# A change to a kernel

A Trainium2 kernel in raw Bass. Each change is traced through the code before it is run; then its result is given, and at the end why.

## The inputs

The reference program's inputs, by name, type and shape:

~~~text
x: float32 [3125, 256]
src: int32 [50000]
dst: int32 [50000]
L0_gnn_W: float32 [256, 256]
L0_gnn_att_src: float32 [8, 32]
L0_gnn_att_dst: float32 [8, 32]
L0_gnn_bias: float32 [256]
L0_gnn_gamma: float32 [256]
L0_gnn_beta: float32 [256]
L0_ffn_router_w: float32 [8, 256]
L0_ffn_w1: float32 [8, 682, 256]
L0_ffn_w2: float32 [8, 256, 682]
L0_ffn_w3: float32 [8, 682, 256]
L1_gnn_W: float32 [256, 256]
L1_gnn_b: float32 [256]
L1_ffn_W_fx: float32 [256, 512]
L1_ffn_b_fx: float32 [512]
L1_ffn_W_x: float32 [256, 512]
L1_ffn_b_x: float32 [512]
L1_ffn_W_slice: float32 [64, 64]
L1_ffn_b_slice: float32 [64]
L1_ffn_W_q: float32 [64, 64]
L1_ffn_W_k: float32 [64, 64]
L1_ffn_W_v: float32 [64, 64]
L1_ffn_W_out: float32 [512, 256]
L1_ffn_b_out: float32 [256]
L1_ffn_temperature: float32 [1, 8, 1, 1]
~~~

## The kernel

This version passes the check below. Parts that the changes do not touch are left out, as marked.

~~~python
from contextlib import ExitStack
import numpy as np
import concourse.bass as bass
from concourse import mybir
F32 = mybir.dt.float32
F32R = mybir.dt.float32r
I32 = mybir.dt.int32
U32 = mybir.dt.uint32
ALU = mybir.AluOpType
ACT = mybir.ActivationFunctionType
AX = mybir.AxisListType.X
N, C, E = 3125, 256, 50000
P, NT = 125, 25
TB = 5
H, D = 8, 32
EP = 128
ET = 392
SB = 14
# ... lines 19 to 26 left out
class Steps:
    def __init__(self, sem):
        self.sem, self.n, self.turn = sem, 0, None
    def __call__(self, eng, ins):
        ins.then_inc(self.sem, 1)
        self.n += 1
        eng.wait_ge(self.sem, self.n if self.turn is None else self.turn * self.k + self.n)
    def loop(self, turn, k):
        self.turn, self.k, self.first = turn, k, self.n
    def end(self, turns):
        assert self.n - self.first == self.k, (self.n - self.first, self.k)
        self.n, self.turn = self.first + self.k * turns, None
class Kernel:
# ... lines 40 to 43 left out
    def sb(self, name, shape, dt=F32, ctx=None):
        return (ctx or self.ctx).enter_context(self.nc.sbuf_tensor(name, shape, dt))
    def sem(self, name):
        s = self.nc.semaphore(name)
        if self.opened is None:
            return self.ctx.enter_context(s)
        self.opened.append(self.layer.enter_context(s))
        return self.opened[-1]
    def gather_sem(self, name):
        return self.ctx.enter_context(self.nc.semaphore(name))
# ... lines 54 to 63 left out
    def dram(self, name, shape, dt=F32):
        return self.nc.dram_tensor(name, shape, dt, kind=SCRATCH).ap()
SCRATCH = "Internal"
def setup(k):
    k.ps = [k.ctx.enter_context(k.nc.psum_tensor(f"bank{i}", [128, 512], F32)) for i in range(8)]
    k.ident = k.sb("ident", [128, 128])
    k.ones = k.sb("ones", [128, 128])
    k.res = k.sb("res", [P, NT, C])
# ... lines 72 to 74 left out
    k.node = k.sb("node", [P, NT])
    k.deg = k.sb("deg", [P, NT])
    k.main_row = k.sb("main_row", [P, NT], I32)
    k.chain_row = k.sb("chain_row", [P, NT], I32)
    k.start_row = k.sb("start_row", [P, NT], I32)
    k.src_e = k.sb("src_e", [EP, ET], I32)
# ... lines 81 to 83 left out
    k.joins = k.sb("joins", [128, ET])
    k.cont_q = k.sb("cont_q", [Q, J * EP])
    k.tile_dst = k.sb("tile_dst", [Q, J], I32)
    k.xh_tab = k.dram("xh_tab", [N, XW])
    k.adst_tab = k.dram("adst_tab", [N, H])
    k.adst_edge = k.dram("adst_edge", [ET * EP, H])
    k.gate = k.sb("gate", [P, 2, NT])
# ... lines 91 to 97 stand in the diff
    k.chains = k.dram("chains", [ET + 1, RW])
def tile_of(a, t):
    return a[:, bass.ds(t, 1), :].rearrange("p a c -> p (a c)")
def first_phase(k):
    nc, st = k.nc, k.steps
    ctx = ExitStack()
    with ctx:
        sb = lambda n, s, d=F32: k.sb(n, s, d, ctx)
        srcq_i, dstq_i = sb("srcq_i", [Q, J * EP], I32), sb("dstq_i", [Q, J * EP], I32)
# ... lines 107 to 111 left out
        before = sb("before", [P, NT])
        tile = sb("tile", [P, NT])
        tile_i = sb("tile_i", [P, NT], I32)
        window = sb("window", [P, NT, EP])
        start, end, last = sb("start", [P, NT]), sb("end", [P, NT]), sb("last", [P, NT])
        last_i, has, t0, t1 = sb("last_i", [P, NT], I32), sb("has", [P, NT]), sb("t0", [P, NT]), sb("t1", [P, NT])
# ... lines 118 to 125 left out
        mark = sb("mark", [1, 1])
# ... lines 127 to 133 left out
        x_in = k.sem("x_in")
# ... lines 135 to 141 left out
        windows_in = k.gather_sem("windows_in")
# ... lines 143 to 149 left out
        def _(sp):
# ... lines 151 to 160 left out
            sp.dma_start(k.start_tab[0:N].rearrange("(p t) -> p t", p=P), start[:, :]).then_inc(starts_out, 16)
            sp.dma_start(k.start_tab[N:N + 1].rearrange("(a b) -> a b", a=1), total[:, :]).then_inc(starts_out, 16)
            sp.wait_ge(starts_out, 32)
            sp.dma_start(end[:, :], k.start_tab[1:N + 1].rearrange("(p t) -> p t", p=P)).then_inc(ends_in, 16)
# ... lines 165 to 167 left out
        def _(act):
            act.dma_start(w[:, :, 0:C], k.a["L0_gnn_W"].rearrange("(a p) c -> p a c", p=128)).then_inc(w_in, 16)
            for i, name in enumerate(("L0_gnn_att_src", "L0_gnn_att_dst")):
                act.dma_start(att[:, i, :], k.a[name].rearrange("(a h) d -> a (h d)", a=1).to_broadcast([128, C])).then_inc(att_in, 16)
            act.dma_start(k.res[:, :, :], k.a["x"].rearrange("(p t) c -> p t c", p=P)).then_inc(x_in, 16)
            norm_roots(k, act, deviations, roots)
            act.sem_inc(xt_made, TB)
            with act.Fori(0, NT // TB) as i:
# ... lines 176 to 183 left out
        def _(pool):
            me = st["pool"]
            nc.gpsimd.memset(srcq_i[:, :], 0).then_inc(padded, 1)
            nc.gpsimd.memset(dstq_i[:, :], N).then_inc(padded, 1)
# ... lines 188 to 192 left out
            nc.gpsimd.iota(k.node[:, :], pattern=[[1, NT]], base=0, channel_multiplier=NT,
# ... lines 194 to 196 left out
            for t in range(NT):
                pool.indirect_dma_start(out=window[:, t, :], out_offset=None, in_=k.dst_pad.rearrange("(a b) -> a b", b=EP),
                                        in_offset=bass.IndirectOffsetOnAxis(ap=tile_i[:, t:t + 1], axis=0)).then_inc(windows_in, 16)
        @block.tensor
        def _(pe):
# ... lines 202 to 209 left out
            nc.tensor.matmul(k.ps[4][:, 0:ET], k.ident[:, 0:1].to_broadcast([128, 128]), k.dst_e[:, :], start=True, stop=True).then_inc(turned, 1)
            nc.tensor.matmul(k.ps[5][:, 0:ET], k.ident[:, EP - 1:EP].to_broadcast([128, 128]), k.dst_e[:, :], start=True, stop=True).then_inc(turned, 1)
            pe.sem_inc(xt_turned, TB)
            pe.sem_inc(projected, TB)
# ... lines 214 to 230 left out
        def _(dve):
# ... lines 232 to 242 left out
            for b, t in enumerate((k.dst_e, k.src_e, k.fwd_e, k.bwd_e)):
# ... lines 244 to 246 left out
                if b == 0:
                    dve.sem_inc(ends_b, 1)
# ... lines 249 to 251 left out
            dve.sem_inc(banks_read, 1)
# ... lines 253 to 261 left out
            dve.sem_inc(taken, TB)
# ... lines 263 to 267 left out
            dve.sem_inc(w_ready, 1)
            dve.wait_ge(x_in, 16)
            norm_stats(k, dve, deviations, roots)
            def norm_body(i):
                for s in range(TB):
# ... lines 273 to 276 left out
                    v.tensor_tensor(tile_of(k.res, t), tile_of(k.res, t), xn[:, s, :], ALU.add).then_inc(xn_made, 1)
# ... lines 278 to 322 left out
    v, me = k.nc.vector, k.steps["dve"]
# ... lines 324 to 337 left out
def spread_phase(k):
    nc, st = k.nc, k.steps
    ctx = ExitStack()
    with ctx:
        sb = lambda n, s, d=F32: k.sb(n, s, d, ctx)
# ... lines 343 to 345 left out
        firsts_in = k.gather_sem("firsts_in")
        starts_out, sparse_in = k.gather_sem("node_starts_out"), k.sem("sparse_in")
# ... lines 348 to 355 left out
        def _(pool):
            for t in range(NT):
                pool.indirect_dma_start(out=k.adst_edge, out_offset=bass.IndirectOffsetOnAxis(ap=k.start_row[:, t:t + 1], axis=0),
                                        in_=k.xh[:, t, XW:RW], in_offset=None, bounds_check=NO_ROW - 1, oob_is_err=False).then_inc(starts_out, 16)
            for j in range(J):
                pool.indirect_dma_start(out=firsts[:, j, :], out_offset=None, in_=k.adst_tab,
                                        in_offset=bass.IndirectOffsetOnAxis(ap=k.tile_dst[:, j:j + 1], axis=0)).then_inc(firsts_in, 16)
            for t in range(SB):
                pool.indirect_dma_start(out=k.slots[0][0][:, t, :], out_offset=None, in_=k.xh_tab,
                                        in_offset=bass.IndirectOffsetOnAxis(ap=k.src_e[:, t:t + 1], axis=0)).then_inc(k.slots[0][1], 16)
# ... lines 366 to 387 left out
R = 4
def rows_slots(k, name, width, slots, ctx):
    return [(k.sb(f"{name}_rows{s}", [EP, SB, width], F32, ctx), k.gather_sem(f"{name}_rows_in{s}")) for s in slots]
def edge_phase(k, name, table, weighted, here):
# ... lines 392 to 396 left out
    rows, rows_in = zip(*k.slots)
    with ctx:
        sb = lambda n, s, d=F32: k.sb(f"{name}_{n}", s, d, ctx)
        sem = lambda n: k.sem(f"{name}_{n}")
        ix = [sb(f"ix{s}", [EP, SB], I32) for s in range(R)]
# ... lines 402 to 410 left out
        ix_made, issuing = sem("ix_made"), sem("issuing")
# ... lines 412 to 418 left out
        def _(sp):
            out_rows = k.parts[0:ET * EP, 0:out_w].rearrange("(b t e) c -> e b t c", t=SB, e=EP)
            dst_rows = k.dst_pad.rearrange("(b e) -> b e", b=NB)
            sp.sem_inc(outs_free, 2)
            def load(b, s, guarded=True):
                if guarded:
                    sp.wait_ge(same_made, b)
                sp.dma_start(dstb[s][:, :], dst_rows[bass.ds(b, 1), :].to_broadcast([EP, SB * EP])).then_inc(dstb_in[s], 16)
            def store(b, s, turn):
# ... lines 428 to 430 left out
                sp.dma_start(out_rows[:, bass.ds(b, 1), :, :].rearrange("e b t c -> e (b t) c"), outs[s][:, :, :]).then_inc(outs_out[s], 16)
                sp.wait_ge(outs_out[s], 16 * turn + 16)
                sp.sem_inc(outs_free, 1)
# ... lines 434 to 443 left out
        def _(pool):
            def gather(b, s):
                pool.wait_ge(sums, b * SB + SB)
                nc.gpsimd.tensor_copy(ix[s][:, :], k.src_e[:, bass.ds(b * SB, SB)]).then_inc(ix_made, 1)
                pool.wait_ge(ix_made, b + 1 - here)
                pool.sem_inc(issuing, 1)
                for t in range(SB):
                    pool.indirect_dma_start(out=rows[s][:, t, :], out_offset=None, in_=table,
                                            in_offset=bass.IndirectOffsetOnAxis(ap=ix[s][:, t:t + 1], axis=0)).then_inc(rows_in[s], 16)
# ... lines 453 to 458 left out
        def _(dve):
            v, me = nc.vector, st["dve"]
            dve.sem_inc(same_made, 1)
            with dve.Fori(0, NB // R) as i:
                if weighted:
                    me.loop(i, 2 * R)
                for s in range(R):
# ... lines 466 to 468 left out
                    v.tensor_tensor(same[s % 2][:, :, :], dstb[s % 2][:, :].rearrange("p (t e) -> p t e", t=SB),
                                    k.dst_e[:, bass.ds(b * SB, SB)].rearrange("p (t a) -> p t a", a=1).to_broadcast([EP, SB, EP]),
                                    ALU.is_equal).then_inc(same_made, 1)
# ... lines 472 to 493 left out
        def _(pe):
            pe.sem_inc(sums, R * SB)
# ... lines 496 to 517 left out
        def _(act):
            act.sem_inc(taken, BK)
            act.sem_inc(weights_made, 1)
            with act.Fori(0, NB // R) as i:
                for s in range(R):
                    b = i * R + s
                    act.wait_ge(outs_free, b + 1)
                    if weighted:
# ... lines 526 to 530 left out
                        nc.scalar.activation(rows[s][:, :, C:C + H], shifted[:, :, :], ACT.Exp).then_inc(weights_made, 1)
# ... lines 532 to 534 left out
def gather_rows(pool, into, table, row, rows_in):
    for t in range(NT):
        pool.indirect_dma_start(out=into[:, t, :], out_offset=None, in_=table,
                                in_offset=bass.IndirectOffsetOnAxis(ap=row[:, t:t + 1], axis=0)).then_inc(rows_in, 16)
def chain_phase(k, name, weighted):
# ... lines 540 to 542 left out
    with ctx:
        sb = lambda n, s, d=F32: k.sb(f"{name}c_{n}", s, d, ctx)
        sem = lambda n: k.sem(f"{name}c_{n}")
# ... lines 546 to 570 left out
        def _(pool):
            if weighted:
# ... lines 573 to 575 left out
                pool.sem_inc(dummies, 1)
# ... lines 577 to 617 left out
        def _(dve):
# ... lines 619 to 652 left out
            dve.sem_inc(rows_made, 1)
def gat_node_phase(k):
# ... lines 655 to 657 left out
    with ctx:
        sb = lambda n, s, d=F32: k.sb(f"gn_{n}", s, d, ctx)
        sem = lambda n: k.sem(f"gn_{n}")
# ... lines 661 to 668 left out
        chains_in = k.gather_sem("gn_chains_in")
# ... lines 670 to 674 left out
        def _(sp):
            for i, name in enumerate(("L0_gnn_bias", "L0_gnn_gamma", "L0_gnn_beta")):
                sp.dma_start(rowv[:, i, :], k.a[name].rearrange("(a c) -> a c", a=1).to_broadcast([P, C])).then_inc(vecs_in, 16)
        @block.gpsimd
        def _(pool):
# ... lines 680 to 682 left out
            for i in range(BODIES):
                tiles = slice(i * TB, (i + 1) * TB)
                node = k.xh[:, tiles, 0:C]
                heads = node.rearrange("p t (h d) -> p t h d", h=H)
                st["pool"](pool, nc.gpsimd.tensor_tensor(heads, heads, wt[:, 2, tiles, :].rearrange("p t (h a) -> p t h a", a=1).to_broadcast([P, TB, H, D]), ALU.mult))
                nc.gpsimd.tensor_tensor(node, node, rowv[:, 0:1, :].to_broadcast([P, TB, C]), ALU.add).then_inc(own_made, 1)
# ... lines 689 to 706 left out
        def _(dve):
# ... lines 708 to 725 left out
            dve.sem_inc(weights_made, 1)
# ... lines 727 to 738 left out
            me(dve, v.tensor_tensor(k.res[:, :, :], k.res[:, :, :], rowv[:, 2:3, :].to_broadcast([P, NT, C]), ALU.add))
            dve.wait_ge(summed, 1)
            me(dve, v.tensor_scalar(mean[:, :], k.ps[0][0:P, 0:C], 1.0 / N, None, ALU.mult))
            def over(row):
                return row.rearrange("p (a c) -> p a c", a=1).to_broadcast([P, TB, C])
# ... lines 744 to 747 left out
            v.tensor_scalar(var[:, :], k.ps[1][0:P, 0:C], 1.0 / N, EPS, ALU.mult, ALU.add).then_inc(dev, 1)
# ... lines 749 to 751 left out
            for i in range(BODIES):
# ... lines 753 to 755 left out
                m = v.tensor_tensor(k.res[:, tiles, :], k.res[:, tiles, :], feat, ALU.add)
            me(dve, m)
class Turning:
# ... lines 759 to 764 left out
    def on_tensor(self, pe, multiply):
        pe.sem_inc(self.turned, TB)
        pe.sem_inc(self.multiplied, TB)
        with pe.Fori(0, NT // TB) as i:
# ... lines 769 to 778 left out
    def on_scalar(self, act):
        act.sem_inc(self.kept, TB)
        with act.Fori(0, NT // TB) as i:
# ... lines 782 to 785 left out
    def on_vector(self, dve, fill, take, steps=0, after=None):
        me, bodies = self.k.steps["dve"], NT // TB
# ... lines 788 to 799 left out
        dve.sem_inc(self.taken, TB)
        fill_body(0)
        with dve.Fori(0, bodies - 1) as i:
# ... lines 803 to 807 left out
def normed(k, out, t):
    return k.nc.vector.tensor_scalar(out, tile_of(k.res, t), k.mv[:, bass.ds(t, 1), 0:1].rearrange("p a c -> p (a c)"),
                                     k.rstd[:, bass.ds(t, 1)], ALU.subtract, ALU.mult)
NE, HID = 8, 682
M = 128
NI = (2 * N + NE * (M - 1)) // M
HB = (0, HID // 4 * 2 + 2, HID)
HW = HB[1]
def router_phase(k):
    nc, st = k.nc, k.steps
    ctx = ExitStack()
    with ctx:
        sb = lambda n, s, d=F32: k.sb(f"r_{n}", s, d, ctx)
        sem = lambda n: k.sem(f"r_{n}")
# ... lines 822 to 825 left out
        oh = sb("oh", [P, 2, NT, NE])
        both, tot, inc, slot = (sb(n, [P, NT, NE]) for n in ("both", "tot", "inc", "slot"))
        expert, item, lane = sb("expert", [P, NE]), sb("item", [P, NI]), sb("lane", [P, M])
        peak, idx, den = sb("peak", [P, NT]), sb("idx", [P, NT]), sb("den", [P, NT])
        tiles, tiles_i, ends, begins = sb("tiles", [P, NE]), sb("tiles_i", [P, NE], I32), sb("ends", [P, NE]), sb("begins", [P, NE])
        pos, hi, lo = sb("pos", [P, 2, NT]), sb("hi", [P, 2, NT]), sb("lo", [P, 2, NT])
        hi_i = sb("hi_i", [P, 2, NT], I32)
        before = sb("before", [P, P])
# ... lines 834 to 839 stand in the diff
        block = ctx.enter_context(nc.Block())
        @block.sync
        def _(sp):
            sp.dma_start(rw[:, :], k.a["L0_ffn_router_w"]).then_inc(rw_in, 16)
            sp.dma_start(k.x1_tab.rearrange("(p t) c -> p t c", p=P), k.res[:, :, :]).then_inc(xn_out, 16)
            sp.wait_ge(logits_done, 1)
            sp.dma_start(k.xn_tab.rearrange("(p t) c -> p t c", p=P), xn1[:, :, :]).then_inc(xn_out, 16)
            sp.wait_ge(xn_out, 32)
        @block.gpsimd
        def _(pool):
            me = st["pool"]
            nc.gpsimd.iota(expert[:, :], pattern=[[1, NE]], base=0, channel_multiplier=0, allow_small_or_imprecise_dtypes=True)
            nc.gpsimd.iota(item[:, :], pattern=[[1, NI]], base=0, channel_multiplier=0, allow_small_or_imprecise_dtypes=True)
            nc.gpsimd.iota(lane[:, :], pattern=[[1, M]], base=0, channel_multiplier=0, allow_small_or_imprecise_dtypes=True)
# ... lines 854 to 857 left out
        def _(pe):
# ... lines 859 to 874 left out
            for j in range(2 * NT):
                m = nc.tensor.matmul(k.ps[2][:, 0:NI], at_lane[:, j, :], at_item[:, j, :], start=(j == 0), stop=(j == 2 * NT - 1))
# ... lines 877 to 884 left out
        def _(dve):
            v, me = nc.vector, st["dve"]
            def wide(a):
                return a[:, :].rearrange("p (t a) -> p t a", a=1).to_broadcast([P, NT, NE])
            def long(a):
                return a[:, :].rearrange("p (a e) -> p a e", a=1).to_broadcast([P, NT, NE])
# ... lines 891 to 900 left out
            dve.sem_inc(logits_done, 1)
# ... lines 902 to 909 left out
            me(dve, v.tensor_scalar(tiles[:, :], expert[:, :], -float(NE), None, ALU.add))
            for j in range(2):
                me(dve, v.tensor_reduce(k.gate[:, j, :], rest[:, :, :], AX, ALU.max))
                me(dve, v.tensor_tensor(hit[:, :, :], rest[:, :, :], wide(k.gate[:, j, :]), ALU.is_equal))
                me(dve, v.tensor_tensor(cand[:, :, :], hit[:, :, :], long(tiles), ALU.mult))
                me(dve, v.tensor_reduce(idx[:, :], cand[:, :, :], AX, ALU.min))
                me(dve, v.tensor_scalar(idx[:, :], idx[:, :], float(NE), None, ALU.add))
                me(dve, v.tensor_tensor(oh[:, j, :, :], wide(idx), long(expert), ALU.is_equal))
# ... lines 918 to 920 left out
            dve.sem_inc(chosen, 1)
            me(dve, v.scalar_tensor_tensor(out=den[:, :], in0=k.gate[:, 0, :], scalar=1e-9, in1=k.gate[:, 1, :], op0=ALU.add, op1=ALU.add))
            me(dve, v.reciprocal(den[:, :], den[:, :]))
            for j in range(2):
                v.tensor_tensor(k.gate[:, j, :], k.gate[:, j, :], den[:, :], ALU.mult)
# ... lines 926 to 930 left out
            me(dve, v.tensor_scalar(tiles[:, :], inc[:, NT - 1, :], float(M - 1), None, ALU.add))
            me(dve, v.tensor_copy(tiles_i[:, :], tiles[:, :]))
            me(dve, v.tensor_single_scalar(tiles_i[:, :], tiles_i[:, :], 7, ALU.logical_shift_right))
# ... lines 934 to 936 left out
            me(dve, v.tensor_scalar(begins[:, :], begins[:, :], float(M), None, ALU.mult))
# ... lines 938 to 942 left out
                me(dve, v.tensor_reduce(pos[:, j, :], cand[:, :, :], AX, ALU.add))
            me(dve, v.tensor_copy(k.place[:, :, :], pos[:, :, :]))
            me(dve, v.tensor_single_scalar(hi_i[:, :, :], k.place[:, :, :], 7, ALU.logical_shift_right))
            me(dve, v.tensor_copy(hi[:, :, :], hi_i[:, :, :]))
            me(dve, v.scalar_tensor_tensor(out=lo[:, :, :], in0=hi[:, :, :], scalar=-float(M), in1=pos[:, :, :], op0=ALU.mult, op1=ALU.add))
            v.tensor_tensor(at_lane[:, :, :], lane[:, :].rearrange("p (a m) -> p a m", a=1).to_broadcast([P, 2 * NT, M]),
                            lo[:, :, :].rearrange("p j (t a) -> p (j t) a", a=1).to_broadcast([P, 2 * NT, M]), ALU.is_equal)
# ... lines 950 to 957 stand in the diff
                                    ends[:, :].rearrange("p (a e) -> p a e", a=1).to_broadcast([P, NI, NE]), ALU.is_ge))
# ... lines 959 to 965 stand in the diff
    HH = HB[a + 1] - HB[a]
    BLOCKS = [(b, min(128, HH - 128 * b)) for b in range(-(-HH // 128))]
    with ctx:
        sb = lambda n, s, d=F32: k.sb(f"w{a}_{n}", s, d, ctx)
        sem = lambda n: k.sem(f"w{a}_{n}")
        raw = [[sb(f"raw{m}{s}", [128, 3, C] if m < 2 else [128, 2, HH]) for s in range(2)] for m in range(3)]
        come = [[sem(f"come{m}{s}") for s in range(2)] for m in range(3)]
# ... lines 973 to 975 left out
        def groups():
            for e in range(NE):
# ... lines 978 to 982 left out
                for blocks in (BLOCKS[0:2], BLOCKS[2:3]):
                    rows, b0 = blocks[0][1], blocks[0][0]
                    ins = [(raw[2][s][:, c, b * 128:b * 128 + n], (b - b0) * C + c * 128, 128) for b, n in blocks for c in range(2)]
                    yield e, 2, rows, ins, [t[0:rows, b0:b0 + len(blocks), e, :] for t in k.w2]
        def bank(n, rows, dst):
            if len(dst.shape) == 2:
                return k.ps[n % 8][0:rows, 0:HH]
            return k.ps[n % 8][0:rows, 0:dst.shape[1] * C].rearrange("p (b c) -> p b c", c=C)
# ... lines 991 to 1005 left out
        def _(pe):
            for n, (e, m, rows, ins, dst) in enumerate(groups()):
# ... lines 1008 to 1010 left out
                for x, at, w in ins:
                    t = nc.tensor.transpose(k.ps[n % 8][0:rows, at:at + w], x, k.ident[0:x.shape[0], 0:x.shape[0]])
                t.then_inc(turned, 1)
        @block.scalar
        def _(act):
            for n, (e, m, rows, ins, dst) in enumerate(groups()):
                act.wait_ge(turned, n + 1)
                nc.scalar.copy(dst[0], bank(n, rows, dst[0])).then_inc(high_made, 1)
        @block.vector
        def _(dve):
            for n, (e, m, rows, ins, dst) in enumerate(groups()):
                dve.wait_ge(high_made, n + 1)
                nc.vector.tensor_tensor(dst[1], bank(n, rows, dst[0]), dst[0], ALU.subtract).then_inc(low_made, 1)
def experts_phase(k, a):
    nc = k.nc
    ctx = ExitStack()
    HH = HB[a + 1] - HB[a]
    BLOCKS = [(b, min(128, HH - 128 * b)) for b in range(-(-HH // 128))]
    X = 4
# ... lines 1030 to 1036 stand in the diff
        h = [sb(f"h{s}", [M, HH]) for s in range(2)]
        ht = [[sb(f"ht{part}{s}", [128, 3, M], F32R) for part in ("high", "low")] for s in range(2)]
        y = [sb(f"y{s}", [M, C]) for s in range(2)]
# ... lines 1040 to 1046 stand in the diff
        TURN, UP, GATE, TH, DOWN = k.ps[0], k.ps[1:3], k.ps[3:5], k.ps[5], k.ps[6:8]
        PRODUCTS = ((0, 0), (0, 1), (1, 0))
        FULL = 2 * M
# ... lines 1050 to 1072 stand in the diff
                    for s in range(2):
                        store(i * 2 + s, s, i)
                        sp.sem_inc(y_free, 1)
            else:
                for s in range(2):
                    load(s, s)
                with sp.Fori(0, NI // 2 - 1) as i:
                    for s in range(2):
                        store(i * 2 + s, s, i)
                        load(i * 2 + s + 2, s)
                for s in range(2):
                    store(NI - 2 + s, s, NI // 2 - 1)
        def steps(eng, start, item, finish):
# ... lines 1086 to 1088 left out
            with eng.Fori(1, NI // X - 1) as j:
                for s in range(X):
                    item(j * X + s, s, j, True)
            for s in range(X):
                item(NI - X + s, s, NI // X - 1, s < X - 2)
            finish()
        @block.tensor
        def _(pe):
            pe.sem_inc(x_turned, X)
            pe.sem_inc(h_turned, 2)
            pe.sem_inc(up, 2)
            pe.sem_inc(down, 2)
            def expert(i):
                return pe.value_load(k.item_expert[0:1, bass.ds(i, 1)], min_val=0, max_val=NE - 1)
            experts = [None] * X
            def turn_x(i, s, turn):
                pe.wait_ge(x_in[s], 16 * turn + 16)
                pe.wait_ge(x_kept, i + 1)
                for c in range(2):
                    m = nc.tensor.transpose(TURN[:, c * M:(c + 1) * M], x[s][:, c * 128:(c + 1) * 128], k.ident[:, :])
                m.then_inc(x_turned, 1)
            def go_up(i, s, e):
                pe.wait_ge(x_kept, i + 2)
                pe.wait_ge(h_made, i + 1)
                for bank, w in ((UP[s], k.w1), (GATE[s], k.w3)):
                    n = 0
                    for c in range(2):
                        for px, pw in PRODUCTS:
                            m = nc.tensor.matmul(bank[:, 0:HH], xt[s][px][:, c, :], w[pw][:, c, bass.ds(e, 1), 0:HH].rearrange("p a h -> p (a h)"),
# ... lines 1118 to 1120 left out
            def turn_h(i, s):
                pe.wait_ge(h_made, i + 3)
                pe.wait_ge(h_kept, i + 1)
                for b, n in BLOCKS:
                    m = nc.tensor.transpose(TH[0:n, b * M:(b + 1) * M], h[s][:, b * 128:b * 128 + n], k.ident[:, :])
                m.then_inc(h_turned, 1)
            def go_down(i, s, e):
                pe.wait_ge(h_kept, i + 2)
                pe.wait_ge(y_kept, i + 1)
                j = 0
                for b, n in BLOCKS:
                    for ph, pw in PRODUCTS:
                        m = nc.tensor.matmul(DOWN[s][:, 0:C], ht[s][ph][0:n, b, :], k.w2[pw][0:n, b, bass.ds(e, 1), :].rearrange("p a c -> p (a c)"),
# ... lines 1134 to 1145 left out
            def item(i, x_slot, turn, more):
# ... lines 1147 to 1150 left out
                if more:
                    turn_x(i + 2, (x_slot + 2) % X, turn + (x_slot + 2) // X)
                turn_h(i - 1, 1 - s)
                go_down(i - 2, s, before)
            def finish():
                turn_h(NI - 1, 1)
                go_down(NI - 2, 0, experts[X - 2])
                go_down(NI - 1, 1, experts[X - 1])
            steps(pe, start, item, finish)
        def keep_y(eng, i, s, pair):
            eng.wait_ge(down, i + 3)
            if a == 0:
                eng.wait_ge(y_free, i + 1)
                nc.scalar.copy(y[s][:, :], DOWN[s][:, 0:C]).then_inc(y_kept, 1)
            else:
                eng.wait_ge(y_in[s], 16 * pair)
                nc.vector.tensor_tensor(y[s][:, :], y[s][:, :], DOWN[s][:, 0:C], ALU.add).then_inc(y_kept, 1)
        @block.scalar
        def _(act):
            if a == 0:
                act.sem_inc(y_kept, 2)
            def keep_x(i, s):
                act.wait_ge(x_turned, i + 1 + X)
                act.wait_ge(up, i + 1)
                nc.scalar.copy(xt[s][0][:, :, :].rearrange("p a m -> p (a m)"), TURN[:, 0:2 * M]).then_inc(x_high, 1)
# ... lines 1176 to 1179 left out
            def keep_h(i, s):
# ... lines 1181 to 1183 left out
                nc.scalar.copy(ht[s][0][0:TAIL, 2, :], TH[0:TAIL, FULL:FULL + M]).then_inc(h_high, 1)
# ... lines 1185 to 1192 left out
            def item(i, x_slot, turn, more):
# ... lines 1194 to 1198 left out
                if a == 0:
                    keep_y(act, i - 2, s, turn * (X // 2) + x_slot // 2)
            def finish():
                keep_h(NI - 1, 1)
                if a == 0:
                    keep_y(act, NI - 2, 0, NI // 2)
                    keep_y(act, NI - 1, 1, NI // 2)
            steps(act, start, item, finish)
        @block.vector
        def _(dve):
            v = nc.vector
            dve.sem_inc(h_made, 2)
            dve.sem_inc(x_kept, 1)
            dve.sem_inc(h_kept, 1)
            if a == 1:
                dve.sem_inc(y_kept, 2)
            def low_x(i, s):
                dve.wait_ge(x_high, i + 1)
                v.tensor_tensor(xt[s][1][:, :, :].rearrange("p a m -> p (a m)"), TURN[:, 0:2 * M], xt[s][0][:, :, :].rearrange("p a m -> p (a m)"), ALU.subtract).then_inc(x_kept, 1)
            def gate(i, s):
# ... lines 1219 to 1221 left out
            def low_h(i, s):
                dve.wait_ge(h_high, i + 1)
                v.tensor_tensor(ht[s][1][:, 0:2, :].rearrange("p b m -> p (b m)"), TH[:, 0:FULL], ht[s][0][:, 0:2, :].rearrange("p b m -> p (b m)"), ALU.subtract)
                v.tensor_tensor(ht[s][1][0:TAIL, 2, :], TH[0:TAIL, FULL:FULL + M], ht[s][0][0:TAIL, 2, :], ALU.subtract).then_inc(h_kept, 1)
            def start():
                low_x(0, 0)
                low_x(1, 1)
                gate(0, 0)
                low_x(2, 0)
                gate(1, 1)
                low_x(3, 1)
                low_h(0, 0)
            def item(i, x_slot, turn, more):
                s = x_slot % 2
                gate(i, s)
# ... lines 1237 to 1239 left out
                if a == 1:
                    keep_y(dve, i - 2, s, turn * (X // 2) + x_slot // 2)
            def finish():
                low_h(NI - 1, 1)
                if a == 1:
                    keep_y(dve, NI - 2, 0, NI // 2)
                    keep_y(dve, NI - 1, 1, NI // 2)
            steps(dve, start, item, finish)
def combine_phase(k):
    nc, st = k.nc, k.steps
    ctx = ExitStack()
    GROUPS = NT // TB
# ... lines 1252 to 1258 stand in the diff
        ys_in = [k.gather_sem(f"c_ys_in{g}") for g in range(GROUPS)]
        block = ctx.enter_context(nc.Block())
# ... lines 1261 to 1266 stand in the diff
                sp.dma_start(t[:, :, :], k.a[name].rearrange("(a p) c -> p a c", p=128)).then_inc(wx_in, 16)
            sp.dma_start(att["b_fx"][:, :], k.a["L1_ffn_b_fx"].rearrange("(a c) -> a c", a=1)).then_inc(small_in, 16)
            with nc.allow_non_contiguous_dma(reason="512 single values"):
                sp.dma_start(att["b_x"][:, :], k.a["L1_ffn_b_x"].rearrange("(a p) -> p a", p=128)).then_inc(small_in, 16)
            sp.dma_start(att["b_slice"][:, :, :], k.a["L1_ffn_b_slice"].rearrange("(a b c) -> a b c", a=1, b=1).to_broadcast([1, H, HD])).then_inc(small_in, 16)
            sp.dma_start(att["temp"][:, :], k.a["L1_ffn_temperature"].rearrange("a h b c -> a (h b c)")).then_inc(small_in, 16)
            sp.dma_start(att["temp_b"][:, :], k.a["L1_ffn_temperature"].rearrange("a h b c -> a (h b c)").to_broadcast([128, H])).then_inc(small_in, 16)
            sp.dma_start(att["b_out"][:, :], k.a["L1_ffn_b_out"].rearrange("(a c) -> a c", a=1).to_broadcast([P, C])).then_inc(bout_in, 16)
            sp.wait_ge(squares0, 1)
            for i, name in enumerate(("L1_ffn_W_slice", "L1_ffn_W_q", "L1_ffn_W_k", "L1_ffn_W_v")):
                for d in range(2):
                    sp.dma_start(att["square"][64 * d:64 * d + 64, i, 64 * d:64 * d + 64], k.a[name]).then_inc(squares_in, 16)
            table = k.xn_tab.rearrange("(p t) c -> p t c", p=P)
            for g in range(GROUPS):
                sp.wait_ge(normed_s, (g + 1) * TB)
                sp.dma_start(table[:, g * TB:(g + 1) * TB, :], xn[:, g * TB:(g + 1) * TB, :]).then_inc(out_done, 16)
            sp.wait_ge(out_done, 16 * GROUPS)
# ... lines 1284 to 1293 stand in the diff
        @block.vector
        def _(dve):
# ... lines 1296 to 1305 stand in the diff
            norm_factors(k, dve, deviations, roots)
            with dve.Fori(0, NT) as t:
                normed(k, tile_of(xn, t), t).then_inc(normed_s, 1)
HD = 64
NP = H * HD // 128
HG = H * HD
def gnn_node_phase(k):
    nc, st = k.nc, k.steps
    ctx = ExitStack()
    with ctx:
        sb = lambda n, s, d=F32: k.sb(f"n_{n}", s, d, ctx)
        sem = lambda n: k.sem(f"n_{n}")
# ... lines 1318 to 1329 left out
        chains_in = k.gather_sem("n_chains_in")
        block = ctx.enter_context(nc.Block())
        @block.sync
        def _(sp):
            sp.dma_start(w[:, :, :], k.a["L1_gnn_W"].rearrange("(a p) c -> p a c", p=128)).then_inc(w_in, 16)
            sp.dma_start(bias[:, :], k.a["L1_gnn_b"].rearrange("(a c) -> a c", a=1).to_broadcast([P, C])).then_inc(bias_in, 16)
# ... lines 1336 to 1378 left out
        def _(dve):
# ... lines 1380 to 1384 left out
            with dve.Fori(0, NT) as t:
                v.scalar_tensor_tensor(out=tile_of(k.res, t), in0=bias[:, :], scalar=part[:, bass.ds(t, 1)], in1=tile_of(k.res, t), op0=ALU.mult, op1=ALU.add)
# ... lines 1387 to 1399 left out
            v.tensor_tensor(r, r, temp[:, :].rearrange("p (h a) -> p h a", a=1).to_broadcast([1, H, HD]), ALU.mult).then_inc(prep, 1)
            for c in range(2):
                v.tensor_tensor(w_comb[:, c, :].rearrange("p (h g) -> p h g", h=H), k.ps[4 + c][:, :].rearrange("p (h g) -> p h g", h=H),
                                temp_b[:, :].rearrange("p (h a) -> p h a", a=1).to_broadcast([128, H, HD]), ALU.mult).then_inc(prep, 1)
# ... lines 1404 to 1415 left out
def attention_phase(k):
    nc, st = k.nc, k.steps
    ctx = ExitStack()
    with ctx:
        sb = lambda n, s, d=F32: k.sb(f"t_{n}", s, d, ctx)
        sem = lambda n: k.sem(f"t_{n}")
# ... lines 1422 to 1440 left out
        T, L, X, U = k.ps[0], (k.ps[1], k.ps[2]), k.ps[3], k.ps[4:8]
# ... lines 1442 to 1447 left out
        def _(sp):
            rows = k.out.rearrange("(p t) c -> p t c", p=P)
            with sp.Fori(0, NT // TB) as i:
                sp.wait_ge(joined, i * TB + TB)
                sp.dma_start(rows[:, bass.ds(i * TB, TB), :], k.res[:, bass.ds(i * TB, TB), :]).then_inc(stored, 16)
            sp.wait_ge(stored, 16 * (NT // TB))
        @block.gpsimd
        def _(pool):
# ... lines 1456 to 1459 left out
            def less_peak(t, s):
                pool.wait_ge(peaked, t + 1)
                g.tensor_tensor(logit[:, s, :, :], logit[:, s, :, :], peak[:, s, :].rearrange("p (h a) -> p h a", a=1).to_broadcast([P, H, HD]), ALU.subtract).then_inc(less, 1)
            def weigh(t, s):
                pool.wait_ge(summed, t + 1)
                g.tensor_tensor(logit[:, s, :, :], logit[:, s, :, :], total[:, s, :].rearrange("p (h a) -> p h a", a=1).to_broadcast([P, H, HD]), ALU.mult).then_inc(weighed, 1)
# ... lines 1466 to 1473 left out
        def _(pe):
            t_ = nc.tensor
            pe.wait_ge(xones, 2)
            def turn(t, s):
# ... lines 1478 to 1557 left out
        def _(act):
            a_ = nc.scalar
            norm_roots(k, act, deviations, roots)
            act.sem_inc(kept, 1)
            act.sem_inc(w_kept, 1)
# ... lines 1563 to 1568 left out
            def keep_w(t, s):
                act.wait_ge(w_turned, t + 1)
                a_.copy(wt[:, bass.ds(t, 1), :, :].rearrange("p b a n -> p (b a n)"), X[:, 0:NP * P]).then_inc(w_kept, 1)
# ... lines 1572 to 1586 left out
            a_.activation(score[:, :, :], score[:, :, :], ACT.Exp, scale=float(HD) ** -0.5).then_inc(mid_act, 1)
        @block.vector
        def _(dve):
# ... lines 1590 to 1592 left out
            dve.sem_inc(biased, 1)
# ... lines 1594 to 1634 left out
            v.tensor_tensor(token[:, :, :], k.ps[3][:, :].rearrange("p (a g) -> p a g", a=NP),
                            diag[:, :].rearrange("p (b g) -> p b g", b=1).to_broadcast([128, NP, 128]), ALU.mult).then_inc(mid, 1)
# ... lines 1637 to 1640 left out
            for d in range(2):
                rows = slice(64 * d, 64 * d + 64)
# ... lines 1643 to 1645 left out
            v.tensor_tensor(score[:, :, :], score[:, :, :], apeak[:, :].rearrange("p (a b) -> p a b", b=1).to_broadcast([128, NP, HD]), ALU.subtract).then_inc(mid_act, 1)
# ... lines 1647 to 1649 left out
            for d in range(2):
                rows = slice(64 * d, 64 * d + 64)
# ... lines 1652 to 1662 left out
            for t in range(NT):
                dve.wait_ge(result, t + 1)
                v.tensor_tensor(k.res[:, t, :], k.res[:, t, :], k.ps[t % 8][0:P, 0:C], ALU.add).then_inc(joined, 1)
def build(nc, out, **arrays):
    ctx = ExitStack()
    with ctx:
# ... lines 1669 to 1680 left out
        with ExitStack() as gat:
            k.xh = k.sb("xh_back", [P, NT, RW], F32, gat)
            k.mains, k.mains_in = k.sb("gat_mains", [P, NT, RW], F32, gat), k.gather_sem("gat_mains_in")
# ... lines 1684 to 1706 left out
        with ExitStack() as gnn:
            k.mains, k.mains_in = k.sb("gnn_mains", [P, NT, RW], F32, gnn), k.gather_sem("gnn_mains_in")
# ... lines 1709 to 1728 left out
~~~

## The check

Each version is built for the chip and then run in the instruction-level simulator with its race detector on. The run must end, and the outputs must be finite and agree with the reference within bounds. A version can fail by a data race, a semaphore race, a deadlock, NaN or inf, wrong values, a read of memory that it has not written, or a refusal by the build. The simulator fills memory that was never written with NaN and refuses most reads of bytes that still belong to an earlier tile.

## Change 1, to the kernel above

~~~diff
--- before.py
+++ after.py
@@ -91,7 +91,9 @@
     k.place = k.sb("place", [P, 2, NT], I32)
     k.item_expert = k.sb("item_expert", [1, NI], I32)
     k.slot_token = k.sb("slot_token", [M, NI], I32)
+    k.slot_row = k.sb("slot_row", [M, NI], I32)
     k.x1_tab, k.xn_tab, k.y_tab = k.dram("x1_tab", [N, C]), k.dram("xn_tab", [N, C]), k.dram("y_tab", [NI * M, C])
+    k.picks_tab = k.dram("picks_tab", [2 * N, C])
     k.dst_pad = k.dram("dst_pad", [ET * EP])
     k.start_tab = k.dram("start_tab", [N + 1])
     k.parts = k.dram("parts", [ET * EP + 1, RW])
@@ -834,6 +836,8 @@
         at_lane, at_item = sb("at_lane", [P, 2 * NT, M]), sb("at_item", [P, 2 * NT, NI])
         over = sb("over", [P, NI, NE])
         of_item = sb("of_item", [P, NI])
+        mark = sb("mark", [P, 2, NT])
+        code, code_i, none = sb("code", [M, NI]), sb("code_i", [M, NI], I32), sb("none", [M, NI])
         rw_in, rw_turned, rw_ready, deviations, roots = (sem(n) for n in ("rw_in", "rw_turned", "rw_ready", "deviations", "roots"))
         logits_done, xn_out, less_peak, exped, chosen, counted, places, tokens = (sem(n) for n in ("logits_done", "xn_out", "less_peak", "exped", "chosen", "counted", "places", "tokens"))
         iotas = sem("iotas")
@@ -950,8 +954,11 @@
             me(dve, v.tensor_tensor(at_item[:, :, :], item[:, :].rearrange("p (a m) -> p a m", a=1).to_broadcast([P, 2 * NT, NI]),
                                     hi[:, :, :].rearrange("p j (t a) -> p (j t) a", a=1).to_broadcast([P, 2 * NT, NI]), ALU.is_equal))
             for j in range(2):
+                m = v.tensor_scalar(mark[:, j, :], k.node[:, :], 2.0, float(2 + j), ALU.mult, ALU.add)
+            me(dve, m)
+            for j in range(2):
                 m = v.tensor_tensor(at_item[:, j * NT:(j + 1) * NT, :], at_item[:, j * NT:(j + 1) * NT, :],
-                                    k.node[:, :].rearrange("p (t a) -> p t a", a=1).to_broadcast([P, NT, NI]), ALU.mult)
+                                    mark[:, j, :].rearrange("p (t a) -> p t a", a=1).to_broadcast([P, NT, NI]), ALU.mult)
             me(dve, m)
             dve.sem_inc(places, 1)
             me(dve, v.tensor_tensor(over[:, :, :], item[:, :].rearrange("p (i a) -> p i a", a=1).to_broadcast([P, NI, NE]),
@@ -959,7 +966,12 @@
             me(dve, v.tensor_reduce(of_item[:, :], over[:, :, :], AX, ALU.add))
             me(dve, v.tensor_scalar(k.item_expert[:, :], of_item[0:1, :], float(NE - 1), None, ALU.min))
             dve.wait_ge(tokens, 1)
-            me(dve, v.tensor_copy(k.slot_token[:, :], k.ps[2][:, 0:NI]))
+            v.tensor_scalar(none[:, :], k.ps[2][:, 0:NI], 0.0, None, ALU.is_equal)
+            me(dve, v.tensor_scalar(code[:, :], k.ps[2][:, 0:NI], -2.0, 0.0, ALU.add, ALU.max))
+            me(dve, v.tensor_copy(code_i[:, :], code[:, :]))
+            me(dve, v.scalar_tensor_tensor(out=code[:, :], in0=none[:, :], scalar=float(2 * N), in1=code[:, :], op0=ALU.mult, op1=ALU.add))
+            v.tensor_copy(k.slot_row[:, :], code[:, :])
+            me(dve, v.tensor_single_scalar(k.slot_token[:, :], code_i[:, :], 1, ALU.logical_shift_right))
 def weights_phase(k, a):
     nc = k.nc
     ctx = ExitStack()
@@ -1030,7 +1042,7 @@
     with ctx:
         sb = lambda n, s, d=F32: k.sb(f"e{a}_{n}", s, d, ctx)
         sem = lambda n: k.sem(f"e{a}_{n}")
-        ix = [sb(f"ix{s}", [M, 1], I32) for s in range(X)]
+        done_out = [k.gather_sem(f"e{a}_done_out{s}") for s in range(2)]
         x = [sb(f"x{s}", [M, C]) for s in range(X)]
         xt = [[sb(f"xt{part}{s}", [128, 2, M], F32R) for part in ("high", "low")] for s in range(2)]
         gated = [sb(f"gated{s}", [M, HH]) for s in range(2)]
@@ -1040,7 +1052,7 @@
         x_in = [k.gather_sem(f"e{a}_x_in{s}") for s in range(X)]
         y_out = [sem(f"y_out{s}") for s in range(2)]
         y_in = [sem(f"y_in{s}") for s in range(2)]
-        ix_made, issuing, x_turned, x_high, x_kept = (sem(n) for n in ("ix_made", "issuing", "x_turned", "x_high", "x_kept"))
+        x_turned, x_high, x_kept = (sem(n) for n in ("x_turned", "x_high", "x_kept"))
         up, silued, h_made, h_turned, h_high, h_kept = (sem(n) for n in ("up", "silued", "h_made", "h_turned", "h_high", "h_kept"))
         down, y_kept, y_free = sem("down"), sem("y_kept"), sem("y_free")
         block = ctx.enter_context(nc.Block())
@@ -1050,23 +1062,33 @@
         TAIL = BLOCKS[2][1]
         @block.gpsimd
         def _(pool):
-            with pool.Fori(0, NI // X) as i:
-                for s in range(X):
-                    pool.wait_ge(x_turned, i * X + s + 1)
-                    nc.gpsimd.tensor_copy(ix[s][:, :], k.slot_token[:, bass.ds(i * X + s, 1)]).then_inc(ix_made, 1)
-                    pool.wait_ge(ix_made, i * X + s + 1)
-                    pool.sem_inc(issuing, 1)
-                    pool.indirect_dma_start(out=x[s][:, :], out_offset=None, in_=k.xn_tab,
-                                            in_offset=bass.IndirectOffsetOnAxis(ap=ix[s][:, 0:1], axis=0)).then_inc(x_in[s], 16)
+            def fetch(i):
+                pool.wait_ge(x_turned, i + 1)
+                pool.indirect_dma_start(out=x[i % X][:, :], out_offset=None, in_=k.xn_tab,
+                                        in_offset=bass.IndirectOffsetOnAxis(ap=k.slot_token[:, i:i + 1], axis=0)).then_inc(x_in[i % X], 16)
+            def send(i):
+                pool.wait_ge(y_kept, i + 3)
+                pool.indirect_dma_start(out=k.picks_tab, out_offset=bass.IndirectOffsetOnAxis(ap=k.slot_row[:, i:i + 1], axis=0),
+                                        in_=y[i % 2][:, :], in_offset=None, bounds_check=2 * N - 1, oob_is_err=False).then_inc(done_out[i % 2], 16)
+            for i in range(NI):
+                fetch(i)
+                if a == 1 and i >= X - 1:
+                    send(i - X + 1)
+            if a == 1:
+                for i in range(NI - X + 1, NI):
+                    send(i)
         @block.sync
         def _(sp):
             rows = k.y_tab.rearrange("(i p) c -> i p c", p=M)
             def load(i, s):
                 sp.dma_start(y[s][:, :], rows[bass.ds(i, 1), :, :].rearrange("a p c -> (a p) c")).then_inc(y_in[s], 16)
             def store(i, s, turn):
-                sp.wait_ge(y_kept, i + 3)
-                sp.dma_start(rows[bass.ds(i, 1), :, :].rearrange("a p c -> (a p) c"), y[s][:, :]).then_inc(y_out[s], 16)
-                sp.wait_ge(y_out[s], 16 * turn + 16)
+                if a == 0:
+                    sp.wait_ge(y_kept, i + 3)
+                    sp.dma_start(rows[bass.ds(i, 1), :, :].rearrange("a p c -> (a p) c"), y[s][:, :]).then_inc(y_out[s], 16)
+                    sp.wait_ge(y_out[s], 16 * turn + 16)
+                else:
+                    sp.wait_ge(done_out[s], 16 * turn + 16)
             if a == 0:
                 sp.sem_inc(y_free, 2)
                 with sp.Fori(0, NI // 2) as i:
@@ -1252,7 +1274,7 @@
     with ctx:
         sb = lambda n, s, d=F32: k.sb(f"c_{n}", s, d, ctx)
         sem = lambda n: k.sem(f"c_{n}")
-        ys = sb("ys", [P, 2, NT, C])
+        ys = sb("ys", [P, NT, 2, C])
         xn = sb("xn", [P, NT, C])
         x1_in, deviations, roots, normed_s, out_done = (sem(n) for n in ("x1_in", "deviations", "roots", "normed", "out_done"))
         squares0 = sem("squares0")
@@ -1261,6 +1283,9 @@
         @block.sync
         def _(sp):
             sp.dma_start(k.res[:, :, :], k.x1_tab.rearrange("(p t) c -> p t c", p=P)).then_inc(x1_in, 16)
+            picks = k.picks_tab.rearrange("(p t j) c -> p t j c", p=P, j=2)
+            for g in range(GROUPS):
+                sp.dma_start(ys[:, g * TB:(g + 1) * TB, :, :], picks[:, g * TB:(g + 1) * TB, :, :]).then_inc(ys_in[g], 16)
             att = k.att
             squares_in, wx_in, small_in, bout_in = k.att_in
             for t, name in ((att["w_x"], "L1_ffn_W_x"), (att["w_fx"], "L1_ffn_W_fx"), (att["w_out"], "L1_ffn_W_out")):
@@ -1284,10 +1309,6 @@
         @block.gpsimd
         def _(pool):
             nc.gpsimd.memset(k.att["square"][:, :, :], 0.0).then_inc(squares0, 1)
-            for t in range(NT):
-                for j in range(2):
-                    pool.indirect_dma_start(out=ys[:, j, t, :], out_offset=None, in_=k.y_tab,
-                                            in_offset=bass.IndirectOffsetOnAxis(ap=k.place[:, j, t:t + 1], axis=0)).then_inc(ys_in[t // TB], 16)
         @block.scalar
         def _(act):
             norm_roots(k, act, deviations, roots)
@@ -1296,10 +1317,10 @@
             v, me = nc.vector, st["dve"]
             dve.wait_ge(x1_in, 16)
             for g in range(GROUPS):
-                dve.wait_ge(ys_in[g], 16 * 2 * TB)
+                dve.wait_ge(ys_in[g], 16)
                 for j in range(2):
                     for t in range(g * TB, (g + 1) * TB):
-                        m = v.scalar_tensor_tensor(out=k.res[:, t, :], in0=ys[:, j, t, :], scalar=k.gate[:, j, t:t + 1], in1=k.res[:, t, :], op0=ALU.mult, op1=ALU.add)
+                        m = v.scalar_tensor_tensor(out=k.res[:, t, :], in0=ys[:, t, j, :], scalar=k.gate[:, j, t:t + 1], in1=k.res[:, t, :], op0=ALU.mult, op1=ALU.add)
                     me(dve, m)
                 for t in range(g * TB, (g + 1) * TB):
                     v.bn_stats(k.stats[:, t, :], k.res[:, t, :])
~~~

### Trace

1. The hunks in order.
- Setup: `k.slot_row` [128, NI] I32 and the DRAM table `k.picks_tab` [2N, C] are added.
- Router tiles: `mark` [P, 2, NT], and `code`, `code_i`, `none` [M, NI].
- Router DVE, marking: `at_item` is multiplied by `mark` = 2·node + 2 + j instead of by `k.node`.
- Router DVE, decoding: bank 2 becomes `none`, `code`, `code_i`, `slot_row` and `slot_token`.
- Experts tiles: the `ix` tiles and the semaphores `ix_made` and `issuing` go; `done_out[2]` comes.
- Experts gpsimd: the `Fori` becomes an unrolled `fetch(i)`, with an added `send(i)` when `a == 1`.
- Experts sync: `store` at `a == 1` only waits for `done_out`.
- Combine: `ys` becomes [P, NT, 2, C], is loaded by five plain DMAs from `picks_tab`, and the wait drops to 16 per group.

2. Constants. NI = (2·3125 + 8·127)//128 = 7266//128 = 56. M = 128 and X = 4, so there are 14 turns of four items. HB = (0, 342, 682).

3. Router codes. `k.node` is p·25 + t, so `mark` runs from 2 to 2·3124 + 3 = 6251. Does an empty slot stay distinguishable from node 0, pick 0? The latter sums to 2 and an empty slot to 0, so `none` is 1 only for the empty slot. `code` is max(v − 2, 0) = 2·node + j. `code_i` is taken before the 2N is added, so `slot_token` = code_i >> 1 gives the node, and 0 for an empty slot. `slot_row` gives 2·node + j, or 6250 for an empty slot. The bound `2 * N - 1` = 6249 drops the latter. All values are small integers, exact in fp32.

4. Router order on DVE. `none` has no increment of its own. Its reader, the `scalar_tensor_tensor`, comes after two `me` waits on later DVE instructions. The Trainium skill states that the Vector engine's queue is strict FIFO and that a same-engine read after a write needs a semaphore or an intervening op; both are present here. The two `mark` writes go to separate slices and the `me(dve, m)` follows before they are read. The rewrite of `code` follows the waited copy to `code_i`. Each op takes at most one PSUM input, bank 2, after `tokens`. These operands close as legal.

5. Space. The permanent growth is 224 bytes per partition. The router gains 200 + 3·224 = 872 bytes. The experts lose their four `ix` tiles. `ys` keeps its size. A total cannot be formed from the printed lines, and the growth is small.

6. `fetch`. The PE starts with `pe.sem_inc(x_turned, X)`, which gives 4. `fetch(0..3)` wait for 1 to 4 and pass at once. `fetch(4)` waits for 5, meaning that x of item 0 was transposed, so `x[0]` is free. `fetch(55)` waits for 56, meaning that item 51 was turned. The index column `k.slot_token[:, i:i + 1]` was written in the router phase, and nothing rewrites it here. The dropped `ix_made` wait only guarded the dropped `ix` tile. At `a == 0`, Pool issues only fetches, so the pacing equals the old one.

7. `send` and `store` counts at `a == 1`. DVE starts `y_kept` at 2, and `keep_y(i)` raises it to i + 3, which is what `send(i)` waits for. Each send adds 16 to `done_out[i % 2]`. `store(i*2+s, s, i)` waits for 16·turn + 16, so the reload of `y[s]` follows the send that reads it. The counts agree if every send gets issued.

8. Are all sends and fetches issued, given that Pool takes them in program order? The Pool stream at `a == 1` begins `fetch(0)`, `fetch(1)`, `fetch(2)`, `fetch(3)`. At i = 3 the test `i >= X - 1` holds, so `send(0)` follows, then `fetch(4)`, `send(1)`, `fetch(5)`. `send(0)` is headed by `pool.wait_ge(y_kept, 3)`. Until that passes, `fetch(4)` is not issued.

9. What raises `y_kept` from 2 to 3? `keep_y(dve, 0, ...)`, called with i − 2 = 0, that is in `item(2)`. DVE's printed `start` holds `low_x` 0 to 3, `gate` 0 and 1, and `low_h(0)`, but no `keep_y`. `keep_y(0)` opens with `eng.wait_ge(down, i + 3)`, that is down ≥ 3. The PE seeds `down` with 2, so `go_down(0)` must finish first.

10. Where does the PE run `go_down(0)`? Its `item(i, ...)` prints, in this order, `turn_x(i + 2, (x_slot + 2) % X, turn + (x_slot + 2) // X)`, `turn_h(i - 1, 1 - s)` and `go_down(i - 2, s, before)`. For i = 2, x_slot = 2 and turn 0, that is `turn_x(4, 0, 1)`, then `turn_h(1, 1)`, then `go_down(0)`. `turn_x(4, 0, 1)` waits for `x_in[0]` ≥ 16·1 + 16 = 32.

11. What has `x_in[0]` received? The semaphore name carries `a`, so this pass has its own. `fetch(0)` gave it 16. The other 16 come from `fetch(4)`, which stands behind `send(0)` on Pool. The cycle is: Pool at `send(0)` needs `y_kept` 3, from DVE's `keep_y(0)`, from the PE's `go_down(0)`, which stands behind `turn_x(4)`, which needs `x_in[0]` = 32 from `fetch(4)`, behind `send(0)`.

12. Can a left-out line break the cycle? The PE's `start` and the lines of `steps` before `Fori(1, ...)` are not printed. DVE's `start` shows x 0 to 3 and gates 0 and 1, so items 2 and 3 must run before the loop. `finish` does `go_down` only for 54 and 55, so 0 to 53 come from `item`. Even if the PE ran `go_down(0)` early, DVE would reach `keep_y(0)` only in `item(2)`. The old Pool stream had no wait on `y_kept`. The cycle is certain from the printed order on every schedule.

13. The combine. `picks` splits rows as (p t j), so row 2·(25p + t) + j lands in `ys[p, t, j]`. Each group gets one DMA of 16, matched by the wait for 16. Every one of the 6250 rows has one sender, so no row would stay unwritten. This part would hold if it were reached.

14. Weighing. The router, the first experts pass and the combine show no fault. In the second experts pass the lag of X − 1 between fetch and send is one item too short for the PE's order. Pool, PE, ACT and DVE should stop there with `y_kept` at 2 and `x_in[0]` at 16. The forecast is a deadlock.

Verdict before the run: it deadlocks (chance of passing: 3 in 100).

### Result

The version deadlocked.

~~~text
DeadlockException: Deadlock detected!
simulate(): machine quiescent with 8 timeline(s) still parked — deadlock:
  Core 0: PL waits for DVE, DVE waits for ACT, ACT waits for PE, PE waits for PL.
  The program has branches, so an instruction said to be still to come may never run.
  Core 0: PL is stuck at I-6205 (RegisterMove, just before kernel.py:1071): e1_y_kept (Sem176) is 2 and must be >= 3. DVE I-8047 (TensorTensor, kernel.py:1189) would add 1, but comes 4 instructions after I-8041, where DVE is stuck; 11 more instructions would add to it.
  Core 0: DVE is stuck at I-8041 (TensorTensor, kernel.py:1239): e1_x_high (Sem255) is 4 and must be >= 5. ACT I-7892 (TensorCopy, kernel.py:1197) would add 1, but comes 1 instruction after I-7891, where ACT is stuck; 7 more instructions would add to it.
  Core 0: ACT is stuck at I-7891 (EventSemaphore, just before kernel.py:1197): e1_x_turned (Sem254) is 8 and must be >= 9. PE I-6841 (Matmult, kernel.py:1130) would add 1, but comes 2 instructions after I-6839, where PE is stuck; 7 more instructions would add to it.
  Core 0: PE is stuck at I-6839 (EventSemaphore, just before kernel.py:1130): e1_x_in0 (Sem246) is 16 and must be >= 32. PL I-6210 (DMACopy, kernel.py:1067) would add 16, but comes 3 instructions after I-6205, where PL is stuck; 12 more instructions would add to it.
  Core 0: SP is stuck at I-11635 (FusedRegOps, just before kernel.py:1084): e1_done_out0 (Sem244) is 0 and must be >= 16. PL I-6206 (DMACopy, kernel.py:1071) would ad
~~~

## Trying a fix

Step 11 found this cycle: PL waits at `send(0)` for `e1_y_kept` 3 over 2, PE at `turn_x(4)` for `e1_x_in0` 32 over 16. DVE's `e1_x_high` 4 of 5 and ACT's `e1_x_turned` 8 of 9 follow. A lag of `X` puts `fetch(4)` first.

~~~diff
--- before.py
+++ after.py
@@ -1073,8 +1073,8 @@
             for i in range(NI):
                 fetch(i)
-                if a == 1 and i >= X - 1:
-                    send(i - X + 1)
+                if a == 1 and i >= X:
+                    send(i - X)
             if a == 1:
-                for i in range(NI - X + 1, NI):
+                for i in range(NI - X, NI):
                     send(i)
         @block.sync
~~~

`send(i)` now follows `fetch(i + 4)`, the last fetch that the PE needs before `go_down(i)`; `fetch(i + 5)` is first needed one item later. The loop sends 0 to 51 and the tail 52 to 55, so each `done_out` still reaches 16·28. The patch adds no tile or semaphore. What remains is a fault in the scatter or the combine that the deadlock hid, but their counts and row numbers agree, so a pass is likely. Chance of passing: 91 in 100.

The patched version passed the check.

The run confirms that the cycle is gone and that the second experts pass and the combine pass the check behind it; the patched version was not run on a chip. The patch cures the fault: `fetch(i + 4)` now stands ahead of `send(i)`. It gives up only the earlier place of sends 0 to 51 in Pool's order, one fetch sooner; sends 52 to 55 stand behind `fetch(55)` in both versions. The scatter and the plain loads of the change stay.

## Why change 1 failed

The deciding rule comes from the code and the message: a queue cannot pass its own wait, and Pool takes its instructions in program order. Before the change the `y_kept` wait stood in `store` on the sync queue, and Pool waited only for `x_turned` and its own `ix_made`, so no fetch stood behind an output. The Trainium skill's page on debugging hangs names unsatisfiable semaphore waits as a cause, so a chip would hang too (not run).

The trace in hindsight. The forecast was right. Steps 8 to 11 decided it.

Step 11's chain leaves out the link where DVE actually stopped, `low_x(4)` through ACT, but both routes end at `turn_x(4)`. Step 12 inferred from printed lines that items 2 and 3 run before the loop, since the head of `steps` and the PE's `start` are left out; `e1_x_turned` at 8 fits that. Its last claim, that the cycle is certain from the printed order, goes too far: it rests on those left-out lines, and DVE's `low_x` call in `item`, where DVE stopped, is left out as well. Step 14's "one item too short" is borne out: the patched version has a lag of `X` and passes. The combine of step 13, which the deadlock left untested, passes there too.

To carry over. When output sends are put into the same in-order queue as input fetches, count how many fetches the consuming pipeline needs before each output appears, and check that all of them stand ahead of the wait of the send for that output.
